# A change to a kernel

A Trainium2 kernel in raw Bass. Each change is traced through the code before it is run; then its result is given, and at the end why.

## The inputs

From the reference program:

~~~python
kernel_name = 'mk_hybrid_d1_jaxref_r8_1b6fe1'
~~~

The reference program's inputs, by name, type and shape:

~~~text
L0_attn_a_hidden_states: float32 [8, 256, 256]
L0_attn_a_q_a_w: float32 [192, 256]
L0_attn_a_q_a_ln_w: float32 [192]
L0_attn_a_q_a_ln_b: float32 [192]
L0_attn_a_q_b_w: float32 [2048, 192]
L0_attn_a_q_rope_w: float32 [1024, 192]
L0_attn_a_kv_a_w: float32 [128, 256]
L0_attn_a_kv_a_ln_w: float32 [64]
L0_attn_a_kv_a_ln_b: float32 [64]
L0_attn_a_kv_b_w: float32 [4096, 64]
L0_attn_a_o_w: float32 [256, 2048]
L0_attn_b_W_in: float32 [1024, 256]
L0_attn_b_conv_w: float32 [512, 512]
L0_attn_b_W_x: float32 [160, 512]
L0_attn_b_W_dt: float32 [512, 128]
L0_attn_b_b_dt: float32 [512]
L0_attn_b_D: float32 [512]
L0_attn_b_W_out: float32 [256, 512]
L0_ffn_gate_cp: float32 [2033]
L0_ffn_up_cp: float32 [2033]
L0_ffn_down_cp: float32 [2033]
~~~

## The kernel

This version passes the check below. Parts that the changes do not touch are left out, as marked.

~~~python
from contextlib import ExitStack
import numpy as np
import concourse.bass as bass
from concourse import mybir
F32 = mybir.dt.float32
F32R = mybir.dt.float32r
ALU = mybir.AluOpType
ACT = mybir.ActivationFunctionType
AX = mybir.AxisListType
P = 128
NB, SEQ, HID = 8, 256, 256
NH, NOPE, ROPE, DV = 16, 128, 64, 128
QL, KVL = 192, 64
QK2 = QL - P
FFN, CONV = 1024, 512
CTRL = 2033
TAPS = 6
EPS = 1e-5
SCALE = 1.0 / float(np.sqrt(NOPE + ROPE))
KT = HID // P
TT = SEQ // P
NTILE = NB * TT
PAIRS = NH // 2
ROWS = FFN * HID // HID
RT = ROWS // P
CHUNK = 512
NCH = NB * SEQ // CHUNK
CT = CHUNK // P
G4 = 4
HG = 8
LEAD = 4
LAST = NB * PAIRS
class Step:
    def __init__(self, b, least):
        self.b, self.least = b, least
    def need(self, eng, sem, per, const):
        if per * self.least + const > 0:
            eng.wait_ge(sem, self.b * per + const)
    def has(self, per, const):
        return per * self.least + const >= 0
def f32r_matmul3(pe, out, hi, lo, whi, wlo, first, last):
    pe.matmul(out, lhsT=hi, rhs=whi, start=first, stop=False, skip_group_check=True)
    pe.matmul(out, lhsT=hi, rhs=wlo, start=False, stop=False, skip_group_check=True)
    return pe.matmul(out, lhsT=lo, rhs=whi, start=False, stop=last, skip_group_check=True)
def build(nc, x, wa, lnw, lnb, wqb, wk, wv, wqr1, wqr2, wo, cos, sin, ident_in, basis, ctrl,
          w_inx, w_inz, w_conv, w_out, d_in, out):
    top = ExitStack()
    with top:
        def sem(name):
            return top.enter_context(nc.semaphore(name))
        def one(stack, name, shape, dt=F32):
            return stack.enter_context(nc.sbuf_tensor(name, shape, dt))
        def pair(stack, name, shape):
            return [one(stack, f"{name}_{p}", shape, F32R) for p in ("hi", "lo")]
        ps = top.enter_context(nc.psum_tensor("ps", [P, 8, 512], F32))
        X = one(top, "X", [P, NTILE * HID])
        ident = one(top, "ident", [P, P])
        half = one(top, "half", [P, CT])
        mrow = one(top, "mrow", [P, CT])
        early = ExitStack()
        wo_s = one(early, "wo_s", [P, NH, HID])
        wv_s = one(early, "wv_s", [P, NH, KVL])
        wk_s = one(early, "wk_s", [P, NH, KVL])
        early.close()
        Wn = one(top, "Wn", [P, 3, RT, HID])
        attn = ExitStack()
        Wq1 = pair(attn, "Wq1", [P, NH, P])
        Wq2s = one(attn, "Wq2s", [P, NH, P], F32R)
        Wq2l = one(attn, "Wq2l", [QK2, NH, P], F32R)
        QT = pair(attn, "QT", [P, NH, SEQ])
        kT = pair(attn, "kT", [P, NB * SEQ])
        Bo = pair(attn, "Bo", [P, PAIRS, HID])
        Wa = pair(attn, "Wa", [P, KT, QL + P])
        lnws = one(attn, "lnws", [P, QL + KVL])
        lnbs = one(attn, "lnbs", [P, QL + KVL])
        cosT = one(attn, "cosT", [P, TT, ROPE])
        sinT = one(attn, "sinT", [P, TT, ROPE])
        cs = one(attn, "cs", [P, TT, 2 * KVL], F32R)
        zc = one(attn, "zc", [P, NTILE * KVL])
        zkn = one(attn, "zkn", [P, TT, P])
        zq = one(attn, "zq", [P, TT, QL])
        xn = one(attn, "xn", [P, TT, HID])
        xaT = pair(attn, "xaT", [P, KT, SEQ])
        ql1 = pair(attn, "ql1", [P, SEQ])
        ql2 = one(attn, "ql2", [P, SEQ], F32R)
        raw = ExitStack()
        wqb_s = one(raw, "wqb_s", [P, NH, QL])
        wqr1_s = one(raw, "wqr1_s", [P, NH, ROPE])
        wqr2_s = one(raw, "wqr2_s", [QK2, NH, ROPE])
        wa_s = one(raw, "wa_s", [P, KT, QL + P])
        raw.close()
        E = one(attn, "E", [P, 2, 4, SEQ])
        PT = pair(attn, "PT", [P, 2, 4, SEQ])
        Qt = one(attn, "Qt", [P, 2, G4, P])
        rtmp = one(attn, "rtmp", [P, G4, ROPE])
        usum = one(attn, "usum", [P, SEQ])
        Us = pair(attn, "Us", [P, 2, SEQ])
        basis_s = one(attn, "basis_s", [P, TAPS, HID])
        ctrl_s = one(attn, "ctrl_s", [P, 3, TAPS])
        rows_s = one(attn, "rows_s", [P, 3, HID])
        sprod = one(attn, "sprod", [P, 3, HID])
        negmax = one(attn, "negmax", [P, 2, 4])
        rowsum = one(attn, "rowsum", [P, 2, 4])
        rinv = one(attn, "rinv", [P, 2, 4])
        st6, mv = one(attn, "st6", [P, TT, 6]), one(attn, "mv", [P, TT, 2])
        vare, rstd = one(attn, "vare", [P, TT]), one(attn, "rstd", [P, TT])
        zst6, zmv = one(attn, "zst6", [P, 2, 6]), one(attn, "zmv", [P, 2, 2])
        zvare, zrstd = one(attn, "zvare", [P, 2]), one(attn, "zrstd", [P, 2])
        ztmp, krtmp, krtmp2 = xn[:, 0, :], xn[:, 1, 0:ROPE], xn[:, 1, ROPE:2 * ROPE]
        attn.close()
        Wg = pair(top, "Wg", [P, KT, FFN])
        Wu = pair(top, "Wu", [P, KT, FFN])
        Wd = pair(top, "Wd", [P, FFN // P, HID])
        xT = pair(top, "xT", [P, KT, NB * SEQ])
        wconv_s = one(top, "wconv_s", [P, 4, CONV])
        winx_s = one(top, "winx_s", [P, 4, HID])
        winz_s = one(top, "winz_s", [P, KT, CONV])
        wout_s = one(top, "wout_s", [P, CONV // P, HID])
        d_s = one(top, "d_s", [P, CONV // P])
        htmp = one(top, "htmp", [P, 2, CHUNK])
        silu = one(top, "silu", [P, 2, CHUNK])
        mst6, mmv = one(top, "mst6", [P, CT, 6]), one(top, "mmv", [P, CT, 2])
        mvare, mrstd = one(top, "mvare", [P, CT]), one(top, "mrstd", [P, CT])
        xnm = one(top, "xnm", [P, CT, HID])
        Co = pair(top, "Co", [P, CONV // P, HID])
        H = pair(top, "H", [P, 4, CHUNK])
        Cz = pair(top, "Cz", [P, KT, CONV])
        Cx = pair(top, "Cx", [P, KT, CONV])
        S = ps[:, 0:2, :]
        ET, U, O, Q, QTp, F = (ps[:, 2 + i, :] for i in range(6))
        mXT, mG, mUP, mO = (ps[:, 2 * i:2 * i + 2, :] for i in range(4))
        x0_loaded, x1_loaded, x_loaded, ident_loaded, half_set = (sem(n) for n in (
            "x0_loaded", "x1_loaded", "x_loaded", "ident_loaded", "half_set"))
        wa_loaded, first_loaded, qa_loaded, qb_loaded, r_loaded, o_loaded = (sem(n) for n in (
            "wa_loaded", "first_loaded", "qa_loaded", "qb_loaded", "r_loaded", "o_loaded"))
        zeroed, wa_hi, wa_lo = sem("zeroed"), sem("wa_hi"), sem("wa_lo")
        wqr_hi, join_q, wq_hi, wq_lo = sem("wqr_hi"), sem("join_q"), sem("wq_hi"), sem("wq_lo")
        join_o, bo_hi, bo_lo = sem("join_o"), sem("bo_hi"), sem("bo_lo")
# ... lines 139 to 143 left out
        qnope_done, rope_mul, qtok_done = sem("qnope_done"), sem("rope_mul"), sem("qtok_done")
        qT_hi, qT_lo = sem("qT_hi"), sem("qT_lo")
        f_hi, f_lo = sem("f_hi"), sem("f_lo")
        fe_chain = sem("fe_chain")
        xvar_done, xrstd_done, xn_done = sem("xvar_done"), sem("xrstd_done"), sem("xn_done")
        zvar_done, zrstd_done = sem("zvar_done"), sem("zrstd_done")
        zscaled, z_done = sem("zscaled"), sem("z_done")
        c_hi, c_lo, x_added = sem("c_hi"), sem("c_lo"), sem("x_added")
        basis_loaded, rows_kept = sem("basis_loaded"), sem("rows_kept")
        tap_mul, tap_add = sem("tap_mul"), sem("tap_add")
        sw_turned, sw_hi, sw_lo = sem("sw_turned"), sem("sw_hi"), sem("sw_lo")
        cw_loaded, cw_joined, cw_hi, cw_lo = sem("cw_loaded"), sem("cw_joined"), sem("cw_hi"), sem("cw_lo")
        gate_full, up_full, down_done = sem("gate_full"), sem("up_full"), sem("down_done")
        silu_done, h_done, h_hi, h_lo = sem("silu_done"), sem("h_done"), sem("h_hi"), sem("h_lo")
        m_chain, m_var, m_rstd, m_xn = sem("m_chain"), sem("m_var"), sem("m_rstd"), sem("m_xn")
        xt_full, xt_hi, xt_lo = sem("xt_full"), sem("xt_hi"), sem("xt_lo")
        m_added, stored = sem("m_added"), sem("stored")
        FE_X, FE_Z = 2, 2
        FE_LINKS = FE_X + TT * FE_Z
        def entries(eng, body):
            body(0, 0)
            with eng.Fori(1, NB - 2) as b:
                body(b, 1)
            body(NB - 2, NB - 2)
            body(NB - 1, NB - 1)
            body(NB, NB)
        BLOCKS = [(Wg, Wu, Wd, FFN // P, 0, 0), (Cz, Cx, Co, CONV // P, NCH, NCH * FFN // P),
                  (Wg, Wu, Wd, FFN // P, 2 * NCH, NCH * (FFN + CONV) // P)]
        M_ALL = NCH * (2 * FFN + CONV) // P
        def chunks(eng, body):
            for k in range(len(BLOCKS)):
                body(k, 0, 0)
                with eng.Fori(1, NCH - 1) as c:
                    body(k, c, 1)
                body(k, NCH - 1, NCH - 1)
            body(len(BLOCKS), 0, 0)
        UNITS = [(0, 0), (1, 0), (0, 1), (1, 1), (0, 2), (1, 2), (2, 0), (2, 1), (2, 2), (0, 3), (1, 3), (2, 3)]
        SWB = [7, 5, 6]
        def unit_views(u):
            w, r = UNITS[u]
            bank = ps[:, SWB[u % 3], :]
            if w < 2:
                dst = (Wg, Wu)[w]
                return [(bank.rearrange("p (k c) -> p k c", k=KT), [d[:, :, r * 2 * P:(r + 1) * 2 * P] for d in dst])]
            return [(bank[:, k * 2 * P:(k + 1) * 2 * P].rearrange("p (o a) -> p a o", a=4),
                     [d[:].rearrange("p (a k) o -> p a k o", k=KT)[:, :, k, r * 64:(r + 1) * 64] for d in Wd])
                    for k in range(KT)]
        def units_at(least, s):
            if least == NB - 1:
                return {4: [0], 5: [1], 6: [2, 3], 7: [4, 5]}.get(s, [])
            return {0: [6, 7, 8], 1: [9, 10], 2: [11]}[s] if least == NB else []
        OB = [4, 6, 0, 1, 2, 3, 4, 0]
        block = top.enter_context(nc.Block())
        @block.tensor
        def _(pe):
            def turn(dst, src):
                return pe.matmul(dst, lhsT=src, rhs=ident[:], is_transpose=True, start=True, stop=True)
            def keep_warm(count):
                for _ in range(count):
                    pe.matmul(O[:, 0:TT * P], lhsT=cs[:, 0, :], rhs=cs[:], start=True, stop=True)
            def join_query(g, first, count):
                for i in range(first, first + count):
                    h = g * HG + i
                    cols = slice(i * KVL, (i + 1) * KVL)
                    pe.matmul(ps[:, 2 * g, cols], lhsT=wqb_s[:, h, 0:P], rhs=wk_s[:, h, :], start=True, stop=True)
                    last = pe.matmul(ps[0:QK2, 2 * g + 1, cols], lhsT=wqb_s[:, h, P:QL], rhs=wk_s[:, h, :],
                                     start=True, stop=True)
                if first + count == HG:
                    last.then_inc(join_q, 1)
            def join_output(s):
                if s in (2, 4):
                    pe.wait_ge(wq_lo, s // 2)
                if s >= 6:
                    pe.wait_ge(bo_lo, 1 if s == 6 else 3)
                for j in range(2):
                    last = pe.matmul(ps[0:KVL, OB[s], j * HID:(j + 1) * HID], lhsT=wv_s[:, 2 * s + j, :],
                                     rhs=wo_s[:, 2 * s + j, :], start=True, stop=True)
                last.then_inc(join_o, 1)
            def turn_x(t, dj):
                t.need(pe, xn_done, 1, dj + 1)
                t.need(pe, f_lo, 5, 5 * dj)
                for k in range(KT):
                    for i in range(TT):
                        c = (k * TT + i) * P
                        last = turn(F[:, c:c + P], xn[:, i, k * P:(k + 1) * P])
                last.then_inc(f_full, 1)
            def latents(t, dj, i):
                t.need(pe, f_lo, 5, 5 * dj + 1 + i)
                rows = slice(i * P, (i + 1) * P)
                for k in range(KT):
                    last = f32r_matmul3(pe, F[:, 0:QL + P], xaT[0][:, k, rows], xaT[1][:, k, rows],
                                        Wa[0][:, k, :], Wa[1][:, k, :], k == 0, k == KT - 1)
                last.then_inc(f_full, 1)
            def turn_k(t, dj):
                t.need(pe, z_done, 2, 2 * dj + 2)
                t.need(pe, f_lo, 5, 5 * dj + 3)
                for i in range(TT):
                    last = turn(F[:, i * P:(i + 1) * P], zkn[:, i, :])
                last.then_inc(f_full, 1)
            def turn_q(t, dj):
                t.need(pe, z_done, 2, 2 * dj + 2)
                t.need(pe, f_lo, 5, 5 * dj + 4)
                for i in range(TT):
                    turn(F[:, i * P:(i + 1) * P], zq[:, i, 0:P])
                    last = turn(F[0:QK2, SEQ + i * P:SEQ + (i + 1) * P], zq[:, i, P:QL])
                last.then_inc(f_full, 1)
# ... lines 250 to 261 left out
            def turn_query(t, dq):
                t.need(pe, qtok_done, 8, dq + 1)
                t.need(pe, qT_lo, 8, dq)
                for j in range(G4):
                    last = turn(QTp[:, j * P:(j + 1) * P], Qt[:, dq % 2, j, :])
                last.then_inc(qt_full, 1)
            def scores(t, s, i):
                t.need(pe, qT_lo, 8, 2 * (s // 2) + i + 1)
                if s == 0 and i == 0:
                    t.need(pe, f_lo, 5, 4)
                t.need(pe, exp_done, 16, 2 * s + i - 1)
                rows, keys = slice(i * P, (i + 1) * P), bass.ds(t.b * SEQ, SEQ)
                for j in range(2):
                    last = f32r_matmul3(pe, S[:, i, j * SEQ:(j + 1) * SEQ], QT[0][:, 2 * s + j, rows],
                                        QT[1][:, 2 * s + j, rows], kT[0][:, keys], kT[1][:, keys], True, True)
                last.then_inc(scores_full, 1)
            def turn_probs(t, s, i):
                t.need(pe, norm_done, 16, 2 * (s - 1) + i + 1)
                t.need(pe, pt_lo, 16, 2 * (s - 1) + i)
                for k in range(TT):
                    for j in range(2):
                        c = (k * 2 + j) * P
                        last = turn(ET[:, c:c + P], E[:, (s - 1) % 2, 2 * i + j, k * P:(k + 1) * P])
                last.then_inc(et_full, 1)
# ... lines 286 to 298 left out
            def output(t, s):
                p = (s - 3) % PAIRS
                t.need(pe, u_lo, 8, s - 2)
                if p == 0:
                    t.need(pe, x_added, 1, 0)
                for i in range(TT):
                    rows = slice(i * P, (i + 1) * P)
                    last = f32r_matmul3(pe, O[:, i * HID:(i + 1) * HID], Us[0][:, (s - 3) % 2, rows],
                                        Us[1][:, (s - 3) % 2, rows], Bo[0][:, p, :], Bo[1][:, p, :],
                                        p == 0 and i == 0, p == PAIRS - 1)
                last.then_inc(o_added, 1)
            def turn_unit(u):
                w, r = UNITS[u]
                pe.wait_ge(rows_kept, 16 * (2 * r + 2))
                if u == 0:
                    pe.wait_ge(rope_mul, LAST)
                if u == 2:
                    pe.wait_ge(qT_lo, LAST)
                if u >= 3:
                    pe.wait_ge(sw_lo, u - 2)
                for k in range(KT):
                    for i in range(2):
# ... lines 321 to 323 left out
            def entry(b, least):
                t = Step(b, least)
                for s in range(8 if least < NB else 3):
                    n = PAIRS * least + s
                    if s == 3 and least + 1 < NB:
# ... lines 329 to 345 left out
                        turn_q(t, 1)
                    if s == 4 and least + 2 < NB:
                        turn_x(t, 2)
                    if n + LEAD - 1 < LAST:
                        turn_query(t, s + LEAD - 1)
                    if s == 7 and least + 2 < NB:
                        latents(t, 2, 1)
                    for u in units_at(least, s):
                        turn_unit(u)
                    if least == NB and s == 0:
                        pe.wait_ge(exp_done, 2 * LAST)
                        turn_mx(Step(0, 0), 0)
            def turn_mx(t, gc):
                t.need(pe, m_xn, 1, gc + 1)
                t.need(pe, xt_lo, KT, KT * gc)
                for k in range(KT):
                    for i in range(CT):
                        last = turn(mXT[:, k, i * P:(i + 1) * P], xnm[:, i, k * P:(k + 1) * P])
                    last.then_inc(xt_full, 1)
            def inner(t, j, W, bank, full):
                cols = bass.ds(t.b * CHUNK, CHUNK)
                for k in range(KT):
                    last = f32r_matmul3(pe, bank, W[0][:, k, j * P:(j + 1) * P], W[1][:, k, j * P:(j + 1) * P],
                                        xT[0][:, k, cols], xT[1][:, k, cols], k == 0, k == KT - 1)
                last.then_inc(full, 1)
            def down(t, nf, m, j, f, W, closes, before=None):
                t.need(pe, h_lo, nf, m - 1)
                if before is not None:
                    t.need(pe, m_added, 1, before)
                for i in range(CT):
                    rows = slice(i * P, (i + 1) * P)
                    last = f32r_matmul3(pe, mO[:, i // 2, (i % 2) * HID:(i % 2 + 1) * HID], H[0][:, (j - 2) % 4, rows],
                                        H[1][:, (j - 2) % 4, rows], W[0][:, f, :], W[1][:, f, :],
                                        f == 0 and i % 2 == 0, closes)
                last.then_inc(down_done, 1)
            def chunk(k, c, least):
                t = Step(c, least)
                if k == len(BLOCKS):
                    _, _, pd, pnf, pc0, pm0 = BLOCKS[k - 1]
                    for j in range(2):
                        down(t, 0, M_ALL + j, j, pnf - 2 + j, pd, j == 1)
                    return
                Wa_, Wb_, Wc_, nf, c0, m0 = BLOCKS[k]
                for j in range(nf):
                    m = m0 + j
                    if j == 0:
                        t.need(pe, xt_lo, KT, KT * (c0 + 1))
                    if k == 1 and least == 0 and j == 0:
                        pe.wait_ge(cw_lo, 1)
                    if k == 0 and least == 0 and j < 3:
                        pe.wait_ge(sw_lo, (9, 11, 12)[j])
                    if k == 0 and least == 0 and j == 0:
                        pe.wait_ge(u_summed, LAST)
                    t.need(pe, silu_done, nf, m - 1)
                    inner(t, j, Wa_, mG[:, j % 2, :], gate_full)
                    if k == 0 and least == 0 and j == 0:
                        pe.wait_ge(x_added, NB)
                    t.need(pe, h_done, nf, m - 1)
                    inner(t, j, Wb_, mUP[:, j % 2, :], up_full)
                    if j >= 2:
                        down(t, nf, m, j, j - 2, Wc_, False, c0 if j == 2 else None)
                    elif least >= 1:
                        down(t, nf, m, j, nf - 2 + j, Wc_, j == 1)
                    elif k >= 1:
                        down(t, nf, m, j, BLOCKS[k - 1][3] - 2 + j, BLOCKS[k - 1][2], j == 1)
                    if j == 2 and not (k == len(BLOCKS) - 1 and least == NCH - 1):
                        turn_mx(t, c0 + 1)
                    if k == 0 and least == NCH - 1 and j == 4:
                        join_conv()
            def join_conv():
                pe.wait_ge(cw_loaded, 16 * 5)
                pe.wait_ge(xt_lo, KT * (NCH + 1))
                for m in range(KT):
                    for k in range(4):
                        last = pe.matmul(mXT[:, m, :], lhsT=winx_s[:, k, m * P:(m + 1) * P], rhs=wconv_s[:, k, :],
                                         start=k == 0, stop=k == 3)
                    last.then_inc(cw_joined, 1)
            t0 = Step(0, 0)
            pe.wait_ge(zeroed, 1)
            keep_warm(24)
            pe.wait_ge(ident_loaded, 16)
            turn_x(t0, 0)
            pe.wait_ge(qa_loaded, 32)
            join_query(0, 0, 2)
            pe.wait_ge(wa_lo, 1)
            latents(t0, 0, 0)
            join_query(0, 2, 5)
            latents(t0, 0, 1)
            join_query(0, 7, 1)
            pe.wait_ge(qb_loaded, 32)
            join_query(1, 0, HG)
            keep_warm(16)
            turn_k(t0, 0)
            turn_q(t0, 0)
            pe.wait_ge(o_loaded, 32)
            join_output(0)
            turn_x(t0, 1)
            join_output(1)
            join_output(2)
            for q in range(LEAD):
                query(t0, q)
# ... lines 447 to 458 left out
        def _(act):
            def copy(dst, src, **kw):
                return act.activation(dst, src, ACT.Copy, **kw)
            def split_x(t, dj):
                t.need(act, f_full, 5, 5 * dj + 1)
                copy(xaT[0][:].rearrange("p k c -> p (k c)"), F).then_inc(f_hi, 1)
            def split_k(t, dj):
                t.need(act, f_full, 5, 5 * dj + 4)
                copy(kT[0][:, bass.ds((t.b + dj) * SEQ, SEQ)], F[:, 0:SEQ]).then_inc(f_hi, 1)
            def split_q(t, dj):
                t.need(act, f_full, 5, 5 * dj + 5)
                if dj:
                    t.need(act, q_full, 8, 8)
                copy(ql1[0][:], F[:, 0:SEQ])
                copy(ql2[0:QK2, :], F[0:QK2, SEQ:2 * SEQ]).then_inc(f_hi, 1)
            def query_weights_rope(g):
                heads = slice(g * HG, (g + 1) * HG)
                copy(Wq1[0][:, heads, KVL:P], wqr1_s[:, heads, :], scale=SCALE)
                for rows in (slice(0, QK2), slice(QK2, P)):
                    last = copy(Wq2s[rows, heads, KVL:P], wqr2_s[:, heads, :], scale=SCALE)
                last.then_inc(wqr_hi, 1)
            def query_weights(g):
                heads = slice(g * HG, (g + 1) * HG)
                act.wait_ge(join_q, g + 1)
                copy(Wq1[0][:, heads, 0:KVL], ps[:, 2 * g, :].rearrange("p (h c) -> p h c", c=KVL), scale=SCALE)
                for rows in (slice(0, QK2), slice(QK2, P)):
                    last = copy(Wq2s[rows, heads, 0:KVL],
                                ps[0:QK2, 2 * g + 1, :].rearrange("p (h c) -> p h c", c=KVL), scale=SCALE)
                last.then_inc(wq_hi, 1)
            def output_weights(s):
                act.wait_ge(join_o, s + 1)
                for j in range(2):
                    last = copy(Bo[0][j * KVL:(j + 1) * KVL, s, :], ps[0:KVL, OB[s], j * HID:(j + 1) * HID])
                last.then_inc(bo_hi, 1)
            def probs(t, s, i):
                t.need(act, et_full, 16, 2 * (s - 1) + i + 1)
                t.need(act, u_full, 8, s - 2)
                copy(PT[0][:, (s - 1) % 2, :, i * P:(i + 1) * P], ET.rearrange("p (a q) -> p a q", q=P)) \
                    .then_inc(pt_hi, 1)
            def exps(t, s, i):
                par = s % 2
                t.need(act, max_done, 16, 2 * s + i + 1)
                t.need(act, et_full, 16, 2 * (s - 2) + i + 1)
                t.need(act, rinv_done, 16, 2 * (s - 2) + i + 1)
                for j in range(2):
                    a = 2 * i + j
                    last = act.activation(E[:, par, a, :], S[:, i, j * SEQ:(j + 1) * SEQ], ACT.Exp,
                                          bias=negmax[:, par, a:a + 1], accum_out=rowsum[:, par, a:a + 1])
                last.then_inc(exp_done, 1)
            def u_lower(t, s):
                t.need(act, u_full, 8, s - 1)
                t.need(act, u_lo, 8, s - 2)
                for j in range(2):
                    last = copy(usum[j * KVL:(j + 1) * KVL, :], U[KVL:2 * KVL, j * SEQ:(j + 1) * SEQ])
                last.then_inc(u_copied, 1)
            def u_split(t, s):
                t.need(act, u_summed, 8, s - 1)
                t.need(act, o_added, 8, s - 3)
                copy(Us[0][:, s % 2, :], usum[:]).then_inc(u_hi, 1)
            def tap_products(t, m):
                if m == 0:
                    t.need(act, basis_loaded, 32, 32)
                    t.need(act, rows_kept, 16, 0)
                if m >= 2:
                    t.need(act, tap_add, TAPS - 1, m - 1)
                for w in range(3):
                    last = copy((rows_s if m == 0 else sprod)[:, w, :], basis_s[:, m, :], scale=ctrl_s[:, w, m:m + 1])
                last.then_inc(tap_mul, 1)
            def q_nope(t, dq):
                t.need(act, q_full, 8, dq + 1)
                t.need(act, qt_full, 8, dq - 1)
                copy(Qt[:, dq % 2, :, 0:KVL], Q.rearrange("p (h f) -> p h f", f=P)[:, :, 0:KVL]).then_inc(qnope_done, 1)
            def q_turned(t, dq):
                idx = dq % 8
                g, i = idx // 2, idx % 2
                t.need(act, qt_full, 8, dq + 1)
                t.need(act, scores_full, 16, 16 * (dq // 8 - 1) + 4 * g + 2 + i + 1)
                copy(QT[0][:, g * G4:(g + 1) * G4, i * P:(i + 1) * P], QTp.rearrange("p (h q) -> p h q", q=P)) \
                    .then_inc(qT_hi, 1)
            def unit_hi(u):
                act.wait_ge(sw_turned, u + 1)
                if u == 6:
                    act.wait_ge(scores_full, 2 * LAST)
                for src, (hi, lo) in unit_views(u):
                    last = copy(hi, src)
                last.then_inc(sw_hi, 1)
            def entry(b, least):
                t = Step(b, least)
                for s in range(8 if least < NB else 3):
                    n = PAIRS * least + s
                    if s in (0, 3) and least < NB:
                        tap_products(t, s)
                    if s == 3 and least + 1 < NB:
                        split_k(t, 1)
                    if 1 <= n <= LAST:
                        probs(t, s, 0)
                    if n < LAST:
                        exps(t, s, 0)
                    if 2 <= n <= LAST + 1:
                        u_lower(t, s)
                    if n + LEAD < LAST:
                        q_nope(t, s + LEAD)
                    if s == 1 and least < NB:
                        t.need(act, u_full, 8, 0)
                        t.need(act, z_done, 2, 2)
                        copy(cs[:, :, 0:KVL],
                             zc[:, bass.ds(b * TT * KVL, TT * KVL)].rearrange("p (i f) -> p i f", f=KVL)).then_inc(c_hi, 1)
                    if n < LAST:
                        exps(t, s, 1)
                    if 1 <= n <= LAST:
                        probs(t, s, 1)
                    if s == 3 and least + 1 < NB:
                        split_q(t, 1)
                    if 2 <= n <= LAST + 1:
                        u_split(t, s)
                    if s in (0, 1) and least < NB:
                        tap_products(t, s + 1)
                    if s == 4 and least + 2 < NB:
                        split_x(t, 2)
                    if n + LEAD - 1 < LAST:
                        q_turned(t, s + LEAD - 1)
                    if s in (4, 5) and least < NB:
                        tap_products(t, s)
                    for u in units_at(least, s):
                        unit_hi(u)
                    if least == NB and s == 0:
                        split_mx(Step(0, 0), 0, 0)
            def split_mx(t, gc, slot):
                for k in range(KT):
                    t.need(act, xt_full, KT, KT * gc + k + 1)
                    copy(xT[0][:, k, bass.ds(slot * CHUNK, CHUNK)], mXT[:, k, :]).then_inc(xt_hi, 1)
            def chunk(k, c, least):
                if k == len(BLOCKS):
                    return
                t = Step(c, least)
                nf, c0, m0 = BLOCKS[k][3:]
                for j in range(nf):
                    m = m0 + j
                    t.need(act, gate_full, nf, m + 1)
                    t.need(act, h_done, nf, m - 1)
                    act.activation(silu[:, j % 2, :], mG[:, j % 2, :], ACT.Silu).then_inc(silu_done, 1)
                    t.need(act, h_done, nf, m + 1)
                    t.need(act, down_done, nf, m - 3)
                    copy(H[0][:, j % 4, :], htmp[:, j % 2, :]).then_inc(h_hi, 1)
                    if j == 2 and not (k == len(BLOCKS) - 1 and least == NCH - 1):
                        split_mx(t, c0 + 1, 0 if least == NCH - 1 else c + 1)
            act.dma_start(wa_s[:], wa).then_inc(wa_loaded, 16)
            t0 = Step(0, 0)
            act.wait_ge(half_set, 1)
            act.activation(mrow[:], half[:], ACT.Exp)
            act.wait_ge(wa_loaded, 16)
            copy(Wa[0][:], wa_s[:]).then_inc(wa_hi, 1)
            split_x(t0, 0)
            act.wait_ge(r_loaded, 32)
            query_weights_rope(0)
            query_weights_rope(1)
            query_weights(0)
            split_k(t0, 0)
            split_q(t0, 0)
            output_weights(0)
            split_x(t0, 1)
            output_weights(1)
            for q in range(LEAD):
                q_nope(t0, q)
                if q == 0:
                    query_weights(1)
                for s in ([2, 3], [4], [5, 6], [7])[q]:
                    output_weights(s)
                if q >= 1:
                    q_turned(t0, q - 1)
            entries(act, entry)
            chunks(act, chunk)
        @block.vector
        def _(dve):
            def minus(dst, src, hi):
                return dve.tensor_tensor(dst, src, hi.bitcast(F32), ALU.subtract)
            def x_stats(t, dj):
                for i in range(TT):
                    last = dve.bn_stats(st6[:, i, :], X[:, bass.ds((t.b + dj) * TT * HID + i * HID, HID)])
                last.then_inc(fe_chain, 1)
            def x_aggregate(t, dj, between):
                t.need(dve, fe_chain, FE_LINKS, FE_LINKS * dj + 1)
                if between is not None:
                    between()
                for i in range(TT):
                    last = dve.bn_aggr(mv[:, i, :], st6[:, i, :])
                last.then_inc(fe_chain, 1)
                t.need(dve, fe_chain, FE_LINKS, FE_LINKS * dj + 2)
                t.need(dve, xrstd_done, 1, dj)
                dve.tensor_scalar(vare[:], mv[:, :, 1], EPS, None, ALU.add).then_inc(xvar_done, 1)
            def x_norm(t, dj):
                t.need(dve, xrstd_done, 1, dj + 1)
                t.need(dve, z_done, 2, 2 * dj)
                for i in range(TT):
                    last = dve.tensor_scalar(xn[:, i, :], X[:, bass.ds((t.b + dj) * TT * HID + i * HID, HID)],
                                             mv[:, i, 0:1], rstd[:, i:i + 1], ALU.subtract, ALU.mult)
                last.then_inc(xn_done, 1)
            def split_x(t, dj):
                t.need(dve, f_hi, 3, 3 * dj + 1)
                minus(xaT[1][:].rearrange("p k c -> p (k c)"), F, xaT[0][:].rearrange("p k c -> p (k c)")) \
                    .then_inc(f_lo, 1)
# ... lines 660 to 672 left out
            def z_norm(t, dj, i):
                t.need(dve, zrstd_done, 2, 2 * dj + i + 1)
                for a, cols in enumerate((slice(0, QL), slice(QL, QL + KVL))):
                    dve.tensor_scalar(ztmp[:, cols], F[:, cols], zmv[:, a, 0:1], zrstd[:, a:a + 1],
                                      ALU.subtract, ALU.mult)
                dve.tensor_tensor(krtmp2.rearrange("p (z e) -> p z e", z=2),
                                  F[:, QL + KVL:QL + P].rearrange("p (z e) -> p z e", z=2)[:, ::-1, :],
                                  sinT[:, i, :].rearrange("p (z e) -> p z e", z=2), ALU.mult).then_inc(f_lo, 1)
            def split_k(t, dj):
                t.need(dve, f_hi, 3, 3 * dj + 2)
                cols = bass.ds((t.b + dj) * SEQ, SEQ)
                minus(kT[1][:, cols], F[:, 0:SEQ], kT[0][:, cols]).then_inc(f_lo, 1)
            def split_q(t, dj):
                t.need(dve, f_hi, 3, 3 * dj + 3)
                minus(ql1[1][:], F[:, 0:SEQ], ql1[0][:])
                minus(ql2[QK2:P, :], F[0:QK2, SEQ:2 * SEQ], ql2[0:QK2, :]).then_inc(f_lo, 1)
            def query_weights_rope(g):
                heads = slice(g * HG, (g + 1) * HG)
                dve.wait_ge(wqr_hi, g + 1)
                for dst, hi, src in (
                        (Wq1[1][:, heads, KVL:P], Wq1[0][:, heads, KVL:P], wqr1_s[:, heads, :]),
                        (Wq2l[:, heads, KVL:P], Wq2s[0:QK2, heads, KVL:P], wqr2_s[:, heads, :])):
                    dve.scalar_tensor_tensor(dst, src, SCALE, hi.bitcast(F32), ALU.mult, ALU.subtract)
            def query_weights(g):
                heads = slice(g * HG, (g + 1) * HG)
                dve.wait_ge(wq_hi, g + 1)
                for dst, hi, src in (
                        (Wq1[1][:, heads, 0:KVL], Wq1[0][:, heads, 0:KVL],
                         ps[:, 2 * g, :].rearrange("p (h c) -> p h c", c=KVL)),
                        (Wq2l[:, heads, 0:KVL], Wq2s[0:QK2, heads, 0:KVL],
                         ps[0:QK2, 2 * g + 1, :].rearrange("p (h c) -> p h c", c=KVL))):
                    last = dve.scalar_tensor_tensor(dst, src, SCALE, hi.bitcast(F32), ALU.mult, ALU.subtract)
                last.then_inc(wq_lo, 1)
            def output_weights(s):
                dve.wait_ge(bo_hi, s + 1)
                for j in range(2):
                    rows = slice(j * KVL, (j + 1) * KVL)
                    last = minus(Bo[1][rows, s, :], ps[0:KVL, OB[s], j * HID:(j + 1) * HID], Bo[0][rows, s, :])
                last.then_inc(bo_lo, 1)
            def maxima(t, s, i):
                t.need(dve, scores_full, 16, 2 * s + i + 1)
                t.need(dve, exp_done, 16, 2 * (s - 2) + i + 1)
                dve.tensor_reduce(negmax[:, s % 2, 2 * i:2 * i + 2], S[:, i, :].rearrange("p (j k) -> p j k", k=SEQ),
                                  AX.X, ALU.max, negate=True).then_inc(max_done, 1)
            def inverse(t, s, i):
                t.need(dve, exp_done, 16, 2 * s + i + 1)
                t.need(dve, norm_done, 16, 2 * (s - 2) + i + 1)
                dve.reciprocal(rinv[:, s % 2, 2 * i:2 * i + 2], rowsum[:, s % 2, 2 * i:2 * i + 2]).then_inc(rinv_done, 1)
            def probs(t, s, i):
                t.need(dve, pt_hi, 16, 2 * (s - 1) + i + 1)
                cols = slice(i * P, (i + 1) * P)
                minus(PT[1][:, (s - 1) % 2, :, cols], ET.rearrange("p (a q) -> p a q", q=P),
                      PT[0][:, (s - 1) % 2, :, cols]).then_inc(pt_lo, 1)
            def u_sum(t, s):
                t.need(dve, u_copied, 8, s - 1)
                for j in range(2):
                    rows = slice(j * KVL, (j + 1) * KVL)
                    last = dve.tensor_tensor(usum[rows, :], U[0:KVL, j * SEQ:(j + 1) * SEQ], usum[rows, :], ALU.add)
                last.then_inc(u_summed, 1)
# ... lines 732 to 742 left out
            def q_turned(t, dq):
                idx = dq % 8
                g, i = idx // 2, idx % 2
                t.need(dve, qT_hi, 8, dq + 1)
                heads, cols = slice(g * G4, (g + 1) * G4), slice(i * P, (i + 1) * P)
                minus(QT[1][:, heads, cols], QTp.rearrange("p (h q) -> p h q", q=P), QT[0][:, heads, cols]) \
                    .then_inc(qT_lo, 1)
            def unit_lo(u):
                dve.wait_ge(sw_hi, u + 1)
                for src, (hi, lo) in unit_views(u):
                    last = minus(lo, src, hi)
                last.then_inc(sw_lo, 1)
            def entry(b, least):
                t = Step(b, least)
                for s in range(8 if least < NB else 3):
                    n = PAIRS * least + s
                    more = least + 2 < NB
# ... lines 760 to 809 left out
                    if least == NB - 1:
# ... lines 811 to 814 left out
                        if s in (3, 4):
                            mx_norm(Step(0, 0), 0, 0, range(2 * (s - 3), 2 * (s - 3) + 2))
                    for u in units_at(least, s):
                        unit_lo(u)
                    if least == NB and s == 0:
                        split_mx(Step(0, 0), 0, 0)
            def mx_stats(t, gc, slot, tiles=range(CT)):
                for i in tiles:
                    last = dve.bn_stats(mst6[:, i, :], X[:, bass.ds(slot * CT * HID + i * HID, HID)])
                if CT - 1 in tiles:
                    last.then_inc(m_chain, 1)
            def mx_aggregate(t, gc, between):
                t.need(dve, m_chain, 2, 2 * gc + 1)
                if between is not None:
                    between()
                for i in range(CT):
                    last = dve.bn_aggr(mmv[:, i, :], mst6[:, i, :])
                last.then_inc(m_chain, 1)
                t.need(dve, m_chain, 2, 2 * gc + 2)
                t.need(dve, m_rstd, 1, gc)
                dve.tensor_scalar(mvare[:], mmv[:, :, 1], EPS, None, ALU.add).then_inc(m_var, 1)
            def mx_norm(t, gc, slot, tiles=range(CT)):
                if 0 in tiles:
                    t.need(dve, m_rstd, 1, gc + 1)
                    t.need(dve, xt_full, KT, KT * gc)
                for i in tiles:
                    last = dve.tensor_scalar(xnm[:, i, :], X[:, bass.ds(slot * CT * HID + i * HID, HID)],
                                             mmv[:, i, 0:1], mrstd[:, i:i + 1], ALU.subtract, ALU.mult)
                if CT - 1 in tiles:
                    last.then_inc(m_xn, 1)
            def split_mx(t, gc, slot):
                for k in range(KT):
                    t.need(dve, xt_hi, KT, KT * gc + k + 1)
                    cols = bass.ds(slot * CHUNK, CHUNK)
                    minus(xT[1][:, k, cols], mXT[:, k, :], xT[0][:, k, cols]).then_inc(xt_lo, 1)
            def product(t, nf, m, j, scalar):
                t.need(dve, silu_done, nf, m + 1)
                t.need(dve, up_full, nf, m + 1)
                t.need(dve, h_lo, nf, m - 1)
                dve.scalar_tensor_tensor(htmp[:, j % 2, :], mUP[:, j % 2, :], scalar, silu[:, j % 2, :],
                                         ALU.mult, ALU.mult).then_inc(h_done, 1)
            def h_split(t, nf, m, j):
                t.need(dve, h_hi, nf, m)
                minus(H[1][:, (j - 1) % 4, :], htmp[:, (j - 1) % 2, :], H[0][:, (j - 1) % 4, :]).then_inc(h_lo, 1)
            def add_output(t, nf, m, gc, slot):
                t.need(dve, down_done, nf, m)
                rows = X[:, bass.ds(slot * CT * HID, CT * HID)]
                dve.tensor_tensor(rows, mO.rearrange("p a b -> p (a b)"), rows, ALU.add).then_inc(m_added, 1)
            def chunk(k, c, least):
                t = Step(c, least)
                if k == len(BLOCKS):
                    h_split(t, 0, M_ALL, 0)
                    add_output(t, 0, M_ALL, 0, NCH - 1)
                    return
                nf, c0, m0 = BLOCKS[k][3:]
                more = not (k == len(BLOCKS) - 1 and least == NCH - 1)
                slot = 0 if least == NCH - 1 else c + 1
                for j in range(nf):
                    m = m0 + j
                    scalar = d_s[:, j:j + 1] if k == 1 else 1.0
                    if j == 0 and more:
                        mx_stats(t, c0 + 1, slot)
                        mx_aggregate(t, c0 + 1, lambda: product(t, nf, m, j, scalar))
                    else:
                        product(t, nf, m, j, scalar)
                    if j > 0 or k > 0 or least > 0:
                        h_split(t, nf, m, j)
                    if j == 1 and (k > 0 or least > 0):
                        add_output(t, nf, m0, c0, NCH - 1 if least == 0 else c - 1)
                    if more:
                        if j == 1:
# ... lines 886 to 940 left out
        def _(pool):
            def x_rsqrt(t, dj):
                t.need(pool, xvar_done, 1, dj + 1)
                t.need(pool, xn_done, 1, dj)
                pool.tensor_tensor(rstd[:], vare[:], half[:, 0:TT], ALU.pow).then_inc(xrstd_done, 1)
            def z_rsqrt(t, dj, i):
                t.need(pool, zvar_done, 2, 2 * dj + i + 1)
                pool.tensor_tensor(zrstd[:], zvare[:], half[:, 0:2], ALU.pow).then_inc(zrstd_done, 1)
            def z_affine(t, dj, i):
                t.need(pool, f_lo, 5, 5 * dj + 2 + i)
                pool.tensor_tensor(ztmp, ztmp, lnws[:], ALU.mult).then_inc(zscaled, 1)
                if i == 0:
                    t.need(pool, f_full, 5, 5 * dj)
                pool.tensor_tensor(zkn[:, i, KVL:P], krtmp, krtmp2, ALU.add)
                t.need(pool, zscaled, 2, 2 * dj + i + 1)
                pool.tensor_tensor(zkn[:, i, 0:KVL], ztmp[:, QL:], lnbs[:, QL:], ALU.add)
                pool.tensor_tensor(zc[:, bass.ds((t.b + dj) * TT * KVL + i * KVL, KVL)], ztmp[:, QL:], lnbs[:, QL:], ALU.add)
                pool.tensor_tensor(zq[:, i, :], ztmp[:, 0:QL], lnbs[:, 0:QL], ALU.add).then_inc(z_done, 1)
            def rope_sum(t, dq):
                t.need(pool, rope_mul, 8, dq + 1)
                dst = Qt[:, dq % 2, :, KVL:P]
                pool.tensor_tensor(dst, dst, rtmp[:], ALU.add).then_inc(qtok_done, 1)
            def normalise(t, s, i):
                t.need(pool, rinv_done, 16, 2 * s + i + 1)
                e = E[:, s % 2, 2 * i:2 * i + 2, :]
                pool.tensor_tensor(e, e, rinv[:, s % 2, 2 * i:2 * i + 2].unsqueeze(2).broadcast_to([P, 2, SEQ]),
                                   ALU.mult).then_inc(norm_done, 1)
            def u_rest(t, s):
                t.need(pool, u_hi, 8, s - 1)
                pool.tensor_tensor(Us[1][:, s % 2, :], usum[:], Us[0][:, s % 2, :].bitcast(F32), ALU.subtract) \
                    .then_inc(u_lo, 1)
            def tap_sum(t, m):
                t.need(pool, tap_mul, TAPS, m + 1)
                if m >= 2:
                    t.need(pool, tap_add, TAPS - 1, m - 1)
                pool.tensor_tensor(rows_s[:], rows_s[:], sprod[:], ALU.add).then_inc(tap_add, 1)
            def entry(b, least):
                t = Step(b, least)
                for s in range(8 if least < NB else 2):
                    n = PAIRS * least + s
                    more = least + 2 < NB
                    if s in (1, 2, 3) and least < NB:
                        tap_sum(t, s)
                    if s in (5, 6) and least < NB:
                        tap_sum(t, s - 1)
                    if s == 1 and more:
                        x_rsqrt(t, 2)
                    if s == 7 and more:
                        z_affine(t, 2, 0)
                    if s == 0 and least + 1 < NB:
                        z_affine(t, 1, 1)
                    if n < LAST:
                        normalise(t, s, 0)
                    if s == 6 and more:
                        z_rsqrt(t, 2, 0)
                    if n + LEAD < LAST:
                        rope_sum(t, s + LEAD)
                    if 2 <= n <= LAST + 1:
                        u_rest(t, s)
                    if s == 7 and more:
                        z_rsqrt(t, 2, 1)
                    if n < LAST:
                        normalise(t, s, 1)
                    if least == NB - 1 and s == 2:
                        m_rsqrt(Step(0, 0), 0)
            def m_rsqrt(t, gc):
                t.need(pool, m_var, 1, gc + 1)
                t.need(pool, m_xn, 1, gc)
                pool.tensor_tensor(mrstd[:], mvare[:], half[:, 0:CT], ALU.pow).then_inc(m_rstd, 1)
            t0 = Step(0, 0)
            pool.memset(half[:], -0.5).then_inc(half_set, 1)
            pool.memset(cs[:].bitcast(F32), 0.0).then_inc(zeroed, 1)
            pool.wait_ge(zeroed, 1)
            x_rsqrt(t0, 0)
            z_rsqrt(t0, 0, 0)
            z_affine(t0, 0, 0)
            z_rsqrt(t0, 0, 1)
            z_affine(t0, 0, 1)
            x_rsqrt(t0, 1)
            for q in range(LEAD):
                rope_sum(t0, q)
                if q == 1:
                    z_rsqrt(t0, 1, 0)
                if q == 2:
                    z_affine(t0, 1, 0)
            z_rsqrt(t0, 1, 1)
            entries(pool, entry)
            for gc in range(1, NCH * len(BLOCKS)):
                m_rsqrt(t0, gc)
        @block.sync
        def _(sp):
            HALF_X = 2 * TT
            xd = x.rearrange("t p d -> p t d")
            xs = X[:, :].rearrange("p (t d) -> p t d", d=HID)
            sp.dma_start(xs[:, 0:TT, :], xd[:, 0:TT, :]).then_inc(x0_loaded, 16)
            sp.dma_start(ident[:], ident_in).then_inc(ident_loaded, 16)
            for g in range(NH // HG):
                if g == 1:
                    for dst, src in ((cosT, cos), (sinT, sin), (lnws, lnw), (lnbs, lnb)):
                        sp.dma_start(dst[:], src).then_inc(first_loaded, 16)
                    sp.dma_start(xs[:, TT:HALF_X, :], xd[:, TT:HALF_X, :]).then_inc(x1_loaded, 16)
                heads, loaded = slice(g * HG, (g + 1) * HG), (qa_loaded, qb_loaded)[g]
                sp.dma_start(wk_s[:, heads, :], wk[:, heads, :]).then_inc(loaded, 16)
                sp.dma_start(wqb_s[:, heads, :], wqb[:, heads, :]).then_inc(loaded, 16)
            for dst, src in ((wqr1_s, wqr1), (wqr2_s, wqr2)):
                sp.dma_start(dst[:], src).then_inc(r_loaded, 16)
            for dst, src in ((wv_s, wv), (wo_s, wo)):
                sp.dma_start(dst[:], src).then_inc(o_loaded, 16)
            sp.dma_start(xs[:, HALF_X:, :], xd[:, HALF_X:, :]).then_inc(x_loaded, 16)
            for b in range(NB):
                if b == 1:
                    sp.wait_ge(bo_lo, PAIRS)
                if b >= 1:
                    sp.wait_ge(tap_add, b * (TAPS - 1))
                    sp.dma_start(Wn[:, :, b - 1, :], rows_s[:]).then_inc(rows_kept, 16)
                sp.dma_start(basis_s[:].rearrange("p m c -> p (m c)"), basis[b]).then_inc(basis_loaded, 16)
                sp.dma_start(ctrl_s[:], ctrl[b]).then_inc(basis_loaded, 16)
            sp.wait_ge(tap_add, NB * (TAPS - 1))
            sp.dma_start(Wn[:, :, NB - 1, :], rows_s[:]).then_inc(rows_kept, 16)
            sp.wait_ge(rows_kept, 16 * NB)
            sp.wait_ge(x_added, NB)
            for dst, src in ((wconv_s, w_conv), (winx_s, w_inx), (winz_s, w_inz), (wout_s, w_out), (d_s, d_in)):
                sp.dma_start(dst[:], src).then_inc(cw_loaded, 16)
            for c in range(NCH):
                sp.wait_ge(m_added, 2 * NCH + c + 1)
                sp.dma_start(out[c * CT:(c + 1) * CT].rearrange("t p d -> p t d"),
                             xs[:, c * CT:(c + 1) * CT, :]).then_inc(stored, 16)
            sp.wait_ge(stored, 16 * NCH)
def spline_basis():
    n = ROWS * HID
    t = np.linspace(0.0, CTRL - 1.0, n, dtype=np.float64)
    i = np.clip(np.floor(t).astype(np.int64), 0, CTRL - 2)
    f = (t - i).astype(np.float32).astype(np.float64)
    first = np.clip(i.reshape(ROWS, HID)[:, 0] - 1, 0, CTRL - TAPS)
    f2, f3 = f * f, f * f * f
    parts = [0.5 * (-f + 2 * f2 - f3), 0.5 * (2 - 5 * f2 + 3 * f3), 0.5 * (f + 4 * f2 - 3 * f3), 0.5 * (f3 - f2)]
    basis = np.zeros((ROWS, TAPS, HID))
    row, col = np.divmod(np.arange(n), HID)
    for k, part in enumerate(parts):
        tap = np.clip(i + k - 1, 0, CTRL - 1) - first[row]
        np.add.at(basis, (row, tap, col), part)
    return basis.astype(np.float32).reshape(RT, P, TAPS * HID), first
def rope_tables():
    inv = 1.0 / 10000.0 ** (np.arange(0, ROPE, 2, dtype=np.float32) / ROPE)
    a = np.outer(np.arange(SEQ, dtype=np.float32), inv)
    cos = np.concatenate([np.cos(a), np.cos(a)], 1).astype(np.float32)
    sin = np.concatenate([-np.sin(a), np.sin(a)], 1).astype(np.float32)
    return [t.reshape(TT, P, ROPE).transpose(1, 0, 2) for t in (cos, sin)]
def kernel(**inputs):
    import concourse.bacc as bacc
    from concourse.bass_utils import run_bass_kernel_spmd
    a = {k: np.asarray(w) for k, w in inputs.items()}
    A, C, FN = "L0_attn_a_", "L0_attn_b_", "L0_ffn_"
    kvb = a[A + "kv_b_w"].reshape(NH, NOPE + DV, KVL)
    qr = a[A + "q_rope_w"].T
    basis, first = spline_basis()
    cos, sin = rope_tables()
    win = first[:, None] + np.arange(TAPS)
    ctrl = np.stack([a[FN + n][win].reshape(RT, P, TAPS) for n in ("gate_cp", "up_cp", "down_cp")], 2)
    w_in = a[C + "W_in"]
    wide = lambda w: np.broadcast_to(w, (P, w.shape[0]))
    arrays = {
        "x": a[A + "hidden_states"].reshape(NTILE, P, HID),
        "wa": np.concatenate([a[A + "q_a_w"], a[A + "kv_a_w"]], 0).T.reshape(KT, P, QL + P).transpose(1, 0, 2),
        "lnw": wide(np.concatenate([a[A + "q_a_ln_w"], a[A + "kv_a_ln_w"]])),
        "lnb": wide(np.concatenate([a[A + "q_a_ln_b"], a[A + "kv_a_ln_b"]])),
        "wqb": a[A + "q_b_w"].reshape(NH, NOPE, QL).transpose(1, 0, 2),
        "wk": kvb[:, :NOPE].transpose(1, 0, 2),
        "wv": kvb[:, NOPE:].transpose(1, 0, 2),
        "wqr1": qr[:P].reshape(P, NH, ROPE),
# ... lines 1111 to 1122 left out
    for name, w in arrays.items():
        w = np.ascontiguousarray(w)
        feeds["in_" + name] = w
        aps[name] = nc.dram_tensor("in_" + name, w.shape, mybir.dt.from_np(w.dtype), kind="ExternalInput").ap()
    aps["out"] = nc.dram_tensor("out_x", (NTILE, P, HID), F32, kind="ExternalOutput").ap()
    build(nc, **aps)
    r = run_bass_kernel_spmd(nc, [feeds], core_ids=[0])
    return r.results[0]["out_x"].reshape(NB, SEQ, HID)
~~~

## The check

Each version is built for the chip and then run in the instruction-level simulator with its race detector on. The run must end, and the outputs must be finite and agree with the reference within bounds. A version can fail by a data race, a semaphore race, a deadlock, NaN or inf, wrong values, a read of memory that it has not written, or a refusal by the build. The simulator fills memory that was never written with NaN and refuses most reads of bytes that still belong to an earlier tile. The race detector takes semaphore waits and drains, with what follows from them, as order. Queue order serves between TensorE's matmuls and transposes, except in the row-tile case below; on another engine it does not order a compute instruction's write after an earlier compute instruction's read, whatever the distance. It also counts as data races, when nothing orders them, two engines on one PSUM bank and 32-partition quadrant, reads included; two matmuls from different row tiles of one tiling mode into one bank and quadrant; and two Pool instructions in which different Q7 cores both read or both write the same 16 partitions, the cores being counted from each operand's start partition. A wait on an engine's compute instruction covers its earlier compute instructions. Most reads of SBUF or PSUM bytes last written under another tensor's name are refused, padding included.

## Change 1, to the kernel above

~~~diff
--- before.py
+++ after.py
@@ -56,7 +56,7 @@
         X = one(top, "X", [P, NTILE * HID])
         ident = one(top, "ident", [P, P])
         half = one(top, "half", [P, CT])
-        mrow = one(top, "mrow", [P, CT])
+        scratch = one(top, "scratch", [P, CT])
         early = ExitStack()
         wo_s = one(early, "wo_s", [P, NH, HID])
         wv_s = one(early, "wv_s", [P, NH, KVL])
@@ -191,7 +191,7 @@
         def units_at(least, s):
             if least == NB - 1:
                 return {4: [0], 5: [1], 6: [2, 3], 7: [4, 5]}.get(s, [])
-            return {0: [6, 7, 8], 1: [9, 10], 2: [11]}[s] if least == NB else []
+            return {0: [6], 1: [7, 8, 9], 2: [10, 11]}[s] if least == NB else []
         OB = [4, 6, 0, 1, 2, 3, 4, 0]
         block = top.enter_context(nc.Block())
         @block.tensor
@@ -393,7 +393,7 @@
                     if k == 1 and least == 0 and j == 0:
                         pe.wait_ge(cw_lo, 1)
                     if k == 0 and least == 0 and j < 3:
-                        pe.wait_ge(sw_lo, (9, 11, 12)[j])
+                        pe.wait_ge(sw_lo, (2, 11, 12)[j])
                     if k == 0 and least == 0 and j == 0:
                         pe.wait_ge(u_summed, LAST)
                     t.need(pe, silu_done, nf, m - 1)
@@ -577,10 +577,10 @@
                         split_x(t, 2)
                     if n + LEAD - 1 < LAST:
                         q_turned(t, s + LEAD - 1)
+                    for u in units_at(least, s):
+                        unit_hi(u)
                     if s in (4, 5) and least < NB:
                         tap_products(t, s)
-                    for u in units_at(least, s):
-                        unit_hi(u)
                     if least == NB and s == 0:
                         split_mx(Step(0, 0), 0, 0)
             def split_mx(t, gc, slot):
@@ -605,7 +605,7 @@
             act.dma_start(wa_s[:], wa).then_inc(wa_loaded, 16)
             t0 = Step(0, 0)
             act.wait_ge(half_set, 1)
-            act.activation(mrow[:], half[:], ACT.Exp)
+            act.activation(scratch[:], half[:], ACT.Exp)
             act.wait_ge(wa_loaded, 16)
             copy(Wa[0][:], wa_s[:]).then_inc(wa_hi, 1)
             split_x(t0, 0)
@@ -1010,7 +1010,6 @@
             t0 = Step(0, 0)
             pool.memset(half[:], -0.5).then_inc(half_set, 1)
             pool.memset(cs[:].bitcast(F32), 0.0).then_inc(zeroed, 1)
-            pool.wait_ge(zeroed, 1)
             x_rsqrt(t0, 0)
             z_rsqrt(t0, 0, 0)
             z_affine(t0, 0, 0)
@@ -1057,7 +1056,6 @@
                 sp.dma_start(ctrl_s[:], ctrl[b]).then_inc(basis_loaded, 16)
             sp.wait_ge(tap_add, NB * (TAPS - 1))
             sp.dma_start(Wn[:, :, NB - 1, :], rows_s[:]).then_inc(rows_kept, 16)
-            sp.wait_ge(rows_kept, 16 * NB)
             sp.wait_ge(x_added, NB)
             for dst, src in ((wconv_s, w_conv), (winx_s, w_inx), (winz_s, w_inz), (wout_s, w_out), (d_s, d_in)):
                 sp.dma_start(dst[:], src).then_inc(cw_loaded, 16)
~~~

### Trace

1. Hunks in order.
 - `mrow` becomes `scratch`, [P, CT], same place on the `top` stack.
 - `units_at` for least == NB becomes 6 | 7,8,9 | 10,11. It touches banks 7, 5, 6, `Wd`, `Wg`, `Wu`, `sw_turned`, `sw_hi`, `sw_lo`.
 - PE's first chunk waits `sw_lo` 2 instead of 9.
 - ACT runs `unit_hi` before `tap_products` at s = 4, 5.
 - The ACT warm-up writes `scratch`.
 - Pool loses `pool.wait_ge(zeroed, 1)`.
 - SP loses `sp.wait_ge(rows_kept, 16 * NB)`.

2. Rename. The only printed user is `act.activation(scratch[:], half[:], ACT.Exp)`, a write. Size and address are unchanged, and nothing printed reads it.

3. New unit split. Does a PSUM bank get reused early? Unit u uses `SWB[u % 3]`: 6→7, 7→5, 8→6, 9→7, 10→5, 11→6. PE waits `sw_lo, u - 2`, so unit 9 waits 7 (unit 6 done), unit 10 waits 8 and unit 11 waits 9. DVE produces 7 at s=0, and 8, 9, 10 at s=1. No step waits on a later unit, and all three engines read the same `units_at`. Part of `turn_unit` is left out.

4. Does `xT` overwrite live attention data now that only unit 6 precedes `split_mx`? From the end of `Wn`: `Wg` 0–16K, `Wu` 16–32K, `Wd` 32–48K, `xT` 48–80K; the old `QT` is 32–64K and `kT` 64–80K. ACT still runs `unit_hi(6)` with `act.wait_ge(scores_full, 2 * LAST)` before `split_mx`, and DVE follows through `sw_hi` and `xt_hi`. The last score reads are ordered. `turn_mx` takes banks 0–1 after `exp_done, 2 * LAST`.

5. Wait 9→2. At j=0 `inner` reads columns 0–127 of `Wg` and `Wu`, which units 0 and 1 supply, so 2 suffices for the data. Banks 2 and 4 are written, neither a unit bank. Bank 5 is first written at j=1, after 11; `down` reads `Wd` and writes banks 6, 7 at j=2, after 12. PE has also already waited for 9 in `turn_unit(11)`.

6. ACT move. At b=7, s=4, `unit_hi(0)` waits for `turn_unit(0)`, which needs `rows_kept` 32 and `rope_mul` 64. Neither needs taps 4 or 5 of b=7. Unit 1 at s=5 also needs only 32; units 2, 3 at s=6 need 64. `rows_kept` 128 is first needed by unit 9 in the final entry, after all taps. No cycle. `basis_s` and `sprod` lie near 154–167K, away from `Wg`/`Wu`.

7. SP removal. Which readers relied on it? The next DMAs fill `wconv_s` through `d_s`, roughly 80–100K, over `Bo` and `Wa`; `x_added, NB` follows the last output matmuls. `rows_s`, near 160K, and `Wn` are not touched. Units reading the last row wait for `rows_kept` 128 on PE themselves. Earlier row DMAs cannot mix counts, since ACT waits `rows_kept` 16*b before refilling `rows_s`. The removal is covered.

8. Pool removal. Its start is now:
 `pool.memset(half[:], -0.5).then_inc(half_set, 1)`
 `pool.memset(cs...).then_inc(zeroed, 1)`
 `x_rsqrt(t0, 0)`, which reads `half[:, 0:TT]`.
 The removed wait covered both memsets. What else orders the write of `half` before this read? In `x_rsqrt(t0, 0)` the first need is `xvar_done` 1; the second, `xn_done` with 1*0+0, emits nothing. `xvar_done` comes from DVE's `tensor_scalar(vare...)`, fed by `st6`, `mv` and `X`. The printed chain is the X load, `fe_chain` 1 and `fe_chain` 2; no `half_set` or `zeroed` is in it.

9. Could an indirect path exist? `half_set` is waited on by ACT and leads to `wa_hi`; `zeroed` is waited on by PE before `keep_warm`. DVE would have to wait for `half_set`, `zeroed` or one of their products before `vare`. PE's first product, `turn_x`, needs `xn_done`, hence the rsqrt itself, so that path is impossible. Of these products only `wa_hi`, taken before or in `between`, would close it; DVE's start lies in left-out lines. The printed functions show no such wait.

10. Does Pool queue order suffice? The check takes waits and drains as order. The Trainium skill says consecutive Pool instructions are no barrier between Q7 cores; here each core reads its own partitions, so stale data is unlikely. But order for the detector is still absent, and the kernel itself guards Pool write-then-read with `zscaled` and `tap_add`. Later `half` readers do not help the first one.

11. Weighing: the unit, chunk, ACT and SP edits close. The first `x_rsqrt` reading `half` after an unwaited Pool memset is the earliest fault and does not depend on timing. The forecast is a data race on `half`, with the unseen DVE start as the remaining doubt.

Verdict before the run: it fails with a data race (chance of passing: 25 in 100).

### Result

The version failed with a data race.

~~~text
RaceCondition: Single-core race (core 0)
READ(half) without proper synchronization with prior op WRITE(half) which is Pool instruction #5, but this READ is only synchronized with Pool instructions through #4.
Prior Instruction I-7995 :  PL Memset out=[dt.float32@half_set:[[4, 128], [1, 4]]] mode=Const constant=3204448256  update:S[half_set]++1
Current Instruction I-7998 :  PL TensorTensor wait:S[xvar_done]>=1 out=[dt.float32@rstd_set:[[2, 128], [1, 2]]] in=[dt.float32@vare_set:[[2, 128], [1, 2]], dt.float32@half_set:[[4, 128], [1, 2]]] op=AluOpType.pow  update:S[xrstd_done]++1
~~~

## Trying a fix

Step 8 found this fault: the prior write, Pool instruction #5 (I-7995), is the memset of `half`. The current read, I-7998, is `x_rsqrt(t0, 0)`; its only wait, `xvar_done` 1, leaves it synchronized through #4. A wait for `half_set` 1 supplies the order.

~~~diff
--- before.py
+++ after.py
@@ -1011,4 +1011,5 @@
             pool.memset(half[:], -0.5).then_inc(half_set, 1)
             pool.memset(cs[:].bitcast(F32), 0.0).then_inc(zeroed, 1)
+            pool.wait_ge(half_set, 1)
             x_rsqrt(t0, 0)
             z_rsqrt(t0, 0, 0)
~~~

The wait orders the memset of `half` before every later Pool read of it, and it cannot deadlock, since its increment comes earlier on the same queue. The `zeroed` wait stays removed: no printed Pool instruction touches `cs` again, PE waits for `zeroed` itself, and ACT fills `cs` after `z_done`. A fault hidden in the unit split or the left-out lines is the remaining, small risk. Chance of passing: 91 in 100.

The patched version passed the check.

The run confirms the wait on `half_set` and shows no further fault in the parts of the change that stay; the patched version was not run on a chip. The patch cures the fault: it adds the missing order and leaves the `cs` memset outside the wait. It gives up part of the Pool removal, since Pool again waits before `x_rsqrt`. A `half_set` wait on DVE before the first `vare` would also order the read.

## Why change 1 failed

The rule that decides the case is the check's: waits and drains, with what follows from them, count as order, and Pool's queue order does not order this read after the write. Before the change, `pool.wait_ge(zeroed, 1)` protected `half`, because a wait on an engine's compute instruction covers its earlier compute instructions.

On a chip harm is unlikely (not run). Both operands have 128 partitions, apparently from the same start, so each Q7 core reads what it wrote itself. The Trainium skill's GPSIMD page has a core start the next instruction after finishing its share, and names stale reads only for partitions that a different core wrote. The message is stricter than that page here.

The trace in hindsight. The forecast was right, by the right cause. Step 8 decided it: it listed what the removed wait covered and found no other order for the first reader of `half`. Step 9 rested partly on DVE's left-out start, where a wait on `wa_hi` before `vare` could have closed the path. The message settles that doubt, and also step 10's question whether queue order serves. The patched version keeps the edits that steps 2 to 7 traced, and its pass supports their closures for the simulator; step 3 leaned on a partly left-out `turn_unit`.

To carry over. When a change removes a wait on a compute engine's semaphore, list every earlier read and write of that engine that the wait covered, not only the write of the buffer it is named for. Look for another chain of waits or drains from each of them to every later conflicting access that relied on the wait. Between TensorE's matmuls and transposes queue order serves, except for two of them from different row tiles of one tiling mode into one bank and quadrant.
